# A change to a kernel

A Trainium2 kernel in raw Bass. Each change is traced through the code before it is run; then its result is given, and at the end why.

## The inputs

From the reference program:

~~~python
kernel_name = 'mk_xattn_ffn_d2_seqx_r4_3a98b7'
~~~

The reference program's inputs, by name, type and shape:

~~~text
x: float32 [4, 512, 512]
ctx_2048: float32 [4, 512, 512]
mask_BxS2_bk0: bool [4, 512]
L0_ffn_gate_w: float32 [1408, 512]
L0_ffn_up_w: float32 [1408, 512]
L0_ffn_down_w: float32 [512, 1408]
L0_ffn_gate_s: float32 [1408]
L0_ffn_up_s: float32 [1408]
L0_ffn_down_s: float32 [512]
L1_ffn_w_gate: float32 [2048, 512]
L1_ffn_w_up: float32 [2048, 512]
L1_ffn_w_down: float32 [512, 2048]
~~~

## The kernel

This version passes the check below. Parts that the changes do not touch are left out, as marked.

~~~python
import concourse.bass as bass
from concourse import mybir
from contextlib import ExitStack
T, D, B, S2 = 2048, 512, 4, 512
I0, I1 = 1408, 2048
P = 128
NT = T // P
TPB = NT // B
KD = D // P
C0, C1 = I0 // P, I1 // P
PAIRS = NT // 2
FP8_MAX, ACT_FLOOR, W_FLOOR = 448.0, 1e-4, 1e-6
Q_EPS, LN_EPS = 1e-5, 1e-5
HALF_OFFSET = 1536.0
ROUND_HALF = 2.0 ** 23 + 0x6600
ROUND_WHOLE = 2.0 ** 23 + 0x6600
# ... lines 17 to 22 left out
def fused_blocks(nc, x, ctx_t, ctx_n, mask, gate_t, up_t, down_t, gate_s, up_s, down_s,
                 wg_t, wu_t, wd_t, had512, had128, eye, half, out):
    fp32, bf16, fp16 = mybir.dt.float32, mybir.dt.bfloat16, mybir.dt.float16
# ... lines 26 to 28 left out
    AX = mybir.AxisListType
    RMAX, RADD = bass.bass_isa.ReduceOp.max, bass.bass_isa.ReduceOp.add
    with ExitStack() as ctx:
        def sb(name, shape, dt=fp32):
            return ctx.enter_context(nc.sbuf_tensor(name, shape, dt))
        def sem(name):
            return ctx.enter_context(nc.semaphore(name))
        X = sb("X", [P, NT, D])
        H512 = sb("H512", [P, KD, D], fp16)
# ... lines 38 to 47 stand in the diff
        ds_bc = sb("ds_bc", [P, D])
        one_bf = sb("one_bf", [1, P], bf16)
        ones = sb("ones", [16, P])
        one_f = ones[0:1, :]
        mbias = sb("mbias", [1, B * S2], bf16)
        vrow = sb("vrow", [1, B])
        valid = sb("valid", [P, B])
# ... lines 55 to 60 left out
        cmx = sb("cmx", [P, B, 16])
        cmx_top = sb("cmx_top", [16, B])
        cmx_diag = sb("cmx_diag", [16, B, 16])
        cinv = sb("cinv", [P, B, 16])
        csd = sb("csd", [P, B, 16])
        KB = 256
        arena = sb("arena", [P, 161 * KB])
        def cut(kb, words, dt=fp32):
            a = arena[:, int(kb * KB):int(kb * KB) + words]
            return a if dt == fp32 else a.bitcast(dt)
# ... lines 71 to 75 left out
        ctxT = cut(96, 4096).rearrange("p (e k m) -> p e k m", e=2, k=KD)
        wdq = cut(112, 4096).rearrange("p (e k m) -> p e k m", e=2, k=KD)
        a_xn = [cut(128 + 2 * u, 512) for u in range(2)]
        a_v = [cut(132 + 2 * u, 512) for u in range(2)]
        a_pow = cut(136, 512)
# ... lines 81 to 86 stand in the diff
        hh = cut(34, 2816, fp16).rearrange("p (c m) -> p c m", c=C0)
# ... lines 88 to 94 stand in the diff
        b_mark = [cut(16 + 4 * u, 1024, bf16) for u in range(2)]
        w1raw = [cut(24, 2048), cut(84, 2048)]
        Wg = cut(34, 4096, bf16).rearrange("p (k i) -> p k i", k=KD)
# ... lines 98 to 100 left out
        ctxs = cut(96, 16384).rearrange("p (e t k m) -> p e t k m", e=B, t=2, k=KD)
# ... lines 102 to 125 left out
        a_sm = sb("a_sm", [P, 2, 3, KD])
# ... lines 127 to 129 left out
        ps = ctx.enter_context(nc.psum_tensor("ps", [P, 8, 512], fp32))
        def bank(i):
            return ps[:, i, :]
        def bank4(i):
            return ps[:, i, :].rearrange("p (k m) -> p k m", k=4)
# ... lines 135 to 144 left out
        prep, ones_r, mask_r, wdq_r, eye16 = (
            sem(n) for n in ("prep", "ones_ready", "mask_ready", "wdq_ready", "eye16"))
        ds_ps, ds_r, valid_ps, valid_r = sem("ds_ps"), sem("ds_ready"), sem("valid_ps"), sem("valid_ready")
        c_amax0, c_amax, c_turned, c_top, c_all, c_small, c_scaled, c_grid = (
            sem("c_" + n) for n in ("amax0", "amax", "max_turned", "max_top", "all", "small", "scaled", "grid"))
        st_step, st_rstd = {}, {}
        for g in "abcd":
            st_step[g], st_rstd[g] = sem(g + "_stat"), sem(g + "_rstd")
        a_xn_r, a_smalls, a_v_r, a_round, a_xdq_r, a_tp, a_xT_r, a_mm, a_add = (
            sem("a_" + n) for n in ("xn_ready", "smalls", "v_ready", "rounding", "xdq_ready", "transposed", "xT_ready", "product", "added"))
        b_xn_r, b_tp, b_xh_r, b_xl_r, b_gu, b_sil_r, b_h_r, b_hh_r, b_hl_r, b_dn, b_scaled, b_add = (
            sem("b_" + n) for n in ("xn_ready", "transposed", "xh_ready", "xl_ready", "gate_up", "silu", "hidden", "hid_hi", "hid_lo", "down", "scaled", "added"))
        ctx2_in = sem("ctx2_in")
        c_xn_r, c_tp, c_xT_r, c_sc, c_neg, c_p_r, c_ptp, c_pT_r, c_ro, c_norm, c_add = (
            sem("c_" + n) for n in ("xn_ready", "transposed", "xT_ready", "scores", "neg_max", "probs", "probs_transposed", "pT_ready", "readout", "norm", "added"))
        d_xn_r, d_tp, d_xh_r, d_xl_r, d_f, d_fsm, d_fr, d_qtp, d_qT_r, d_gu, d_sil_r, d_h_r = (
            sem("d_" + n) for n in ("xn_ready", "transposed", "xh_ready", "xl_ready", "fwht", "front_smalls", "front_rounded", "q_transposed", "qT_ready", "gate_up", "silu", "hidden"))
        d_bf0, d_bfp, d_bfl = sem("d_butterfly_first"), sem("d_butterfly_pool"), sem("d_butterfly_last_tile")
        d_hl_r = sem("d_hT_low")
# ... lines 164 to 169 stand in the diff
        def tile_of(t, j):
            return t[:, bass.ds(j, 1), :].rearrange("p a d -> p (a d)")
        def wait(eng, s, v):
            if not isinstance(v, int) or v > 0:
                eng.wait_ge(s, v)
        def tiles(eng, body, lead, lag, start=None, stop=None):
# ... lines 176 to 181 left out
                    body(2 * pair + u, u)
            for k in range(end, NT + lag if stop is None else stop):
# ... lines 184 to 189 stand in the diff
            return t[:, e, :].unsqueeze(2).to_broadcast([P, 16, P])
        def at(k, n):
# ... lines 192 to 213 left out
            return w1_src[2][:, 4 * (n - 8):4 * (n - 8) + 4, :]
        @block.sync
# ... lines 216 to 222 stand in the diff
            sp.dma_start(X[:, 0, :], x_v[:, 0, :]).then_inc(x0_in[0], 16)
            for dst, src in ((mhalf[:, :], half), (I32[:, :], eye)):
                sp.dma_start(dst, src).then_inc(const_in, 16)
            sp.dma_start(X[:, 1, :], x_v[:, 1, :]).then_inc(x0_in[1], 16)
            sp.dma_start(ctxT[:, 0, 3, :], ctx_t[0][3 * P:4 * P, :]).then_inc(cT0_in[3], 16)
            sp.dma_start(X[:, 2:4, :], x_v[:, 2:4, :]).then_inc(x_in[0], 16)
# ... lines 229 to 233 left out
            sp.dma_start(H512[:, :, :], had512.rearrange("(k p) m -> p k m", p=P)).then_inc(had_in, 16)
            x_load(2)
            x_load(3)
            def w1a_load(k):
                if k >= 2:
                    sp.wait_ge(w1a_done, 3 * (k - 1))
# ... lines 240 to 251 stand in the diff
            for e in range(B):
                if e:
                    sp.wait_ge(ctx2_in, 32 * e)
                for t, src in enumerate((ctx_t, ctx_n)):
                    sp.dma_start(ctxs[:, B - 1 - e, t, :, :], src[e].rearrange("(k p) m -> p k m", p=P)).then_inc(ctx2_in, 16)
            sp.wait_ge(w1a_done, 3 * NT)
            sp.wait_ge(b_add, NT)
# ... lines 259 to 328 left out
        def _(act):
# ... lines 330 to 337 left out
            def context_back(e, b):
                act.wait_ge(c_round, rounds_by(e, b))
                for n in range(4):
                    last = nc.scalar.activation(wdq[:, e % 2, b, n * P:n * P + P], wdq[:, e % 2, b, n * P:n * P + P], ACT.Copy,
                                                scale=csd[:, e, 4 * b + n:4 * b + n + 1])
                last.then_inc(wdq_r, 1)
            def a_scale(j):
                u = j % 2
                act.wait_ge(a_smalls, 3 * j + 3)
                wait(act, a_round, 4 * j - 4)
                for b in range(KD):
                    nc.scalar.activation(a_v[u][:, b * P:b * P + P], a_xn[u][:, b * P:b * P + P], ACT.Copy,
                                         scale=a_sm[:, u, 2, b:b + 1]).then_inc(a_v_r, 1)
            def a_back(j):
                u = j % 2
                act.wait_ge(a_round, 4 * j + 4)
                wait(act, a_tp, j - 1)
                for b in range(KD):
                    nc.scalar.activation(a_xdq[u][:, b * P:b * P + P], a_q[u][:, b * P:b * P + P], ACT.Copy,
                                         scale=a_sm[:, u, 1, b:b + 1]).then_inc(a_xdq_r, 1)
            def a_evac(j):
# ... lines 359 to 367 stand in the diff
                                         accum_out=wabs[:, i, k:k + 1]).then_inc(w1a_done, 1)
            def b_evac(j):
                at = j % 4 * P
                act.wait_ge(b_tp, j + 1)
                wait(act, b_gu, C0 * (j // 2 - 1))
                nc.scalar.activation(xhT[:, :, at:at + P], bank4(2 + j % 2), ACT.Copy).then_inc(b_xh_r, 1)
            def b_silu(g, c):
                n = C0 * g + c
                act.wait_ge(b_gu, n + 1)
                wait(act, b_h_r, n - 1)
                nc.scalar.activation(b_sil[n % 2], bank(n % 2)[:, 0:2 * P], ACT.Silu, scale=gs[:, c:c + 1]).then_inc(b_sil_r, 1)
            def b_high(g, c):
                n, at = C0 * g + c, g % 2 * 2 * P
                act.wait_ge(b_h_r, n + 1)
                if c == 0:
# ... lines 383 to 434 stand in the diff
            a_scale(0)
            context_scaled(0, 1)
            context_scaled(0, 2)
            context_scaled(0, 3)
            a_scale(1)
            context_back(0, 0)
# ... lines 441 to 588 left out
        def _(dve):
# ... lines 590 to 600 left out
            def norm(g, j, u, dst, ready):
                r = room[g]
                dve.wait_ge(st_rstd[g], j + 1)
                V.tensor_scalar(dst, tile_of(X, j), mv[r][:, u, 0:1], rstd[r][:, u, :], ALU.subtract, ALU.mult).then_inc(ready, 1)
            def first_context_max(b):
                dve.wait_ge(cT0_in[b], 16)
                V.tensor_reduce(cmx[:, 0, 4 * b:4 * b + 4], ctxT[:, 0, b, :].rearrange("p (n m) -> p n m", m=P), AX.X, ALU.max,
                                apply_absolute_value=True).then_inc(c_amax0, 1)
            def context_max(e):
                dve.wait_ge(cT_in[e], 16)
# ... lines 611 to 622 stand in the diff
                w, grid = wdq[:, e % 2, b, :], ctxT[:, e % 2, b, :]
                dve.wait_ge(c_scaled, 4 * e + b + 1)
                V.tensor_scalar(grid.bitcast(i32), w.bitcast(i32), EXPONENT, None, ALU.bitwise_and).then_inc(c_grid, 1)
                dve.wait_ge(c_grid, 8 * e + 2 * b + 1)
                V.tensor_scalar(grid, grid, E4M3_LEAST, ROUND_E4M3, ALU.max, ALU.mult).then_inc(c_grid, 1)
            def context_rounding(e, b):
                w, grid = wdq[:, e % 2, b, :], ctxT[:, e % 2, b, :]
                dve.wait_ge(c_grid, 8 * e + 2 * b + 2)
                V.tensor_tensor(w, w, grid, ALU.add).then_inc(c_round, 1)
                dve.wait_ge(c_round, rounds_by(e, b) - 1)
                V.tensor_tensor(w, w, grid, ALU.subtract).then_inc(c_round, 1)
            def a_stats(j):
                if j < 2:
                    dve.wait_ge(x0_in[j], 16)
                else:
                    dve.wait_ge(x_in[j // 4], 16)
                stats("a", j, j % 2)
            def a_norm(j):
                u = j % 2
# ... lines 642 to 648 stand in the diff
                                apply_absolute_value=True).then_inc(a_smalls, 1)
                dve.wait_ge(a_smalls, n + 1)
                V.tensor_scalar(back, a, ACT_FLOOR, 1.0 / FP8_MAX, ALU.max, ALU.mult).then_inc(a_smalls, 1)
                dve.wait_ge(a_smalls, n + 2)
                V.reciprocal(to8, back).then_inc(a_smalls, 1)
            def a_grids(j):
                u, n = j % 2, 4 * j
                dve.wait_ge(a_v_r, 4 * j + 4)
                wait(dve, a_round, n)
                V.tensor_scalar(a_pow.bitcast(i32), a_v[u].bitcast(i32), EXPONENT, None, ALU.bitwise_and).then_inc(a_round, 1)
                dve.wait_ge(a_round, n + 1)
                V.tensor_scalar(a_grid, a_pow, E4M3_LEAST, ROUND_E4M3, ALU.max, ALU.mult).then_inc(a_round, 1)
            def a_rounding(j):
                u, n = j % 2, 4 * j
                dve.wait_ge(a_round, n + 2)
# ... lines 664 to 683 stand in the diff
            for b in range(KD):
                first_context_max(b)
            a_stats(1)
            context_top(0)
            a_norm(0)
            context_scales(0)
# ... lines 690 to 703 left out
            V.tensor_copy(I16[:, :], I32[:, :]).then_inc(eye16, 1)
            a_stats(2)
            a_residual(0)
            b_stats(0)
            a_norm(2)
# ... lines 709 to 717 stand in the diff
                V.tensor_scalar(mbias[:, :], mrow[:, :], 1.0, -MASKED, ALU.subtract, ALU.mult).then_inc(mask_r, 1)
            def weight_scales():
                dve.wait_ge(w1a_done, 3 * NT)
                V.tensor_reduce(wsum[:, :], wabs[:, :, :], AX.X, ALU.add).then_inc(prep, 1)
                dve.wait_ge(prep, 2)
                V.tensor_scalar(wscale[:, :], wtot[:, :], 1.0 / (D * I1), Q_EPS, ALU.mult, ALU.max).then_inc(prep, 1)
# ... lines 724 to 726 left out
            def b_hidden(g, c):
                n = C0 * g + c
                dve.wait_ge(b_sil_r, n + 1)
                wait(dve, b_hl_r, n - 1)
                V.scalar_tensor_tensor(b_h[n % 2], bank(n % 2)[:, 2 * P:4 * P], us[:, c:c + 1], b_sil[n % 2],
                                       ALU.mult, ALU.mult).then_inc(b_h_r, 1)
            def h_low(g, c):
                n, at = C0 * g + c, g % 2 * 2 * P
                dve.wait_ge(b_hh_r, n + 1)
                if c == 0:
                    wait(dve, b_dn, 2 * g - 2)
                V.tensor_tensor(hl[:, c, at:at + 2 * P], b_h[n % 2], hh[:, c, at:at + 2 * P], ALU.subtract).then_inc(b_hl_r, 1)
            def round_weights(n, u, i):
# ... lines 740 to 743 left out
                V.scalar_tensor_tensor(W1[:, bass.ds(n, 1), :].rearrange("p a w -> p (a w)"), w1raw[u], thr[:, bass.ds(i, 1)],
                                       b_mark[u], ALU.is_gt, ALU.subtract).then_inc(w1_done, 1)
            def b_down(j):
                t = j % 4
                dve.wait_ge(b_dn, j + 1)
                wait(dve, b_add, j - 1)
                V.tensor_tensor(b_tmp[t % 2], bank(6 + t % 2), ds_bc[:, :], ALU.mult).then_inc(b_scaled, 1)
# ... lines 751 to 832 stand in the diff
            def c_body(k, u):
                w = 1 - u
# ... lines 835 to 1025 left out
        def _(pe):
            M = nc.tensor.matmul
            def transposes(dst, src, eye_sb, done):
                for b in range(KD):
                    last = nc.tensor.transpose(dst[:, b, :], src[:, b * P:b * P + P], eye_sb)
                last.then_inc(done, 1)
            def a_turn(j):
# ... lines 1033 to 1062 stand in the diff
            def gate_up_b(g, c):
                n, at = C0 * g + c, g % 2 * 2 * P
                wait(pe, b_h_r, n - 1)
                for i, W in enumerate((gW, uW)):
                    order = [(part, b) for b in range(KD) for part in (xhT, xlT)]
                    if n == 0:
                        order = [(part, b) for part in (xhT, xlT) for b in range(KD)]
                    for part, b in order:
                        if n == 0 and i == 0 and b == 0:
                            pe.wait_ge(b_xh_r if part is xhT else b_xl_r, 2)
                        last = M(bank(n % 2)[:, 2 * P * i:2 * P * i + 2 * P], W[:, b, c * P:c * P + P], part[:, b, at:at + 2 * P],
                                 start=(b == 0 and part is xhT), stop=(b == KD - 1 and part is xlT))
                last.then_inc(b_gu, 1)
# ... lines 1076 to 1081 stand in the diff
                    for part in (hh, hl):
                        last = M(bank(6 + j % 2), part[:, c, at:at + P], dW[:, c, :],
# ... lines 1084 to 1123 stand in the diff
                w = 1 - u
                if on(k + 1):
                    pe.wait_ge(c_xn_r, k + 2)
                    wait(pe, c_xT_r, k)
                    transposes(bank4(w), c_xn[w], I32[:, :], c_tp)
# ... lines 1129 to 1177 left out
            def q_turn(j):
                pe.wait_ge(d_fr, j + 1)
                for b in range(KD):
                    last = nc.tensor.transpose(qT_bank[:, b, :], drh[:, b, :, 0], I16[:, :])
                last.then_inc(d_qtp, 1)
            def gate_up(k, u, n):
# ... lines 1184 to 1186 left out
                for i, W in enumerate((Wg, Wu)):
                    for b in range(KD):
                        last = M(bank(2 * (n % 2) + i), d_qT[u][:, b, :], W[:, b, D * n:D * n + D],
                                 start=(b == 0), stop=(b == KD - 1))
                last.then_inc(d_gu, 1)
            pe.wait_ge(const_in, 32)
            max_turn(0)
            pe.wait_ge(ones_r, 2)
            max_spread(0)
# ... lines 1196 to 1204 stand in the diff
            b_turn(1)
            pe.wait_ge(gu_in, 32)
            for g in range(PAIRS):
                b_group(g)
            pe.wait_ge(b_scaled, NT)
            pe.wait_ge(valid_r, 1)
# ... lines 1211 to 1345 left out
~~~

## The check

Each version is built for the chip and then run in the instruction-level simulator with its race detector on. The run must end, and the outputs must be finite and agree with the reference within bounds. A version can fail by a data race, a semaphore race, a deadlock, NaN or inf, wrong values, a read of memory that it has not written, or a refusal by the build. The simulator fills memory that was never written with NaN and refuses most reads of bytes that still belong to an earlier tile. The race detector takes semaphore waits and drains, with what follows from them, as order. Queue order serves between TensorE's matmuls and transposes, except in the row-tile case below; on another engine it does not order a compute instruction's write after an earlier compute instruction's read, whatever the distance. It also counts as data races, when nothing orders them, two engines on one PSUM bank and 32-partition quadrant, reads included; two matmuls from different row tiles of one tiling mode into one bank and quadrant; and two Pool instructions in which different Q7 cores both read or both write the same 16 partitions, the cores being counted from each operand's start partition. A wait on an engine's compute instruction covers its earlier compute instructions. Most reads of SBUF or PSUM bytes last written under another tensor's name are refused, padding included.

## Change 1, to the kernel above

~~~diff
--- before.py
+++ after.py
@@ -38,10 +38,11 @@
         I32 = sb("I32", [P, P])
         I16 = sb("I16", [P, P], fp16)
         mhalf = sb("mhalf", [P, 1])
-        bn, mv, carrier, ve, rstd = {}, {}, {}, {}, {}
+        bn, mv, carrier, ve, rstd, shift = {}, {}, {}, {}, {}, {}
         for r in ("a", "b"):
             bn[r], mv[r], carrier[r] = sb("bn_" + r, [P, 2, 6]), sb("mv_" + r, [P, 2, 2]), sb("carrier_" + r, [P, 2])
             ve[r], rstd[r] = sb("ve_" + r, [P, 2, 1]), sb("rstd_" + r, [P, 2, 1])
+            shift[r] = sb("shift_" + r, [P, 2, 1])
         room = {"a": "a", "b": "b", "c": "a", "d": "b"}
         gs = sb("gs", [P, C0])
         us = sb("us", [P, C0])
@@ -81,6 +82,8 @@
         a_grid = cut(138, 512)
         a_t = cut(140, 512)
         a_q = [cut(142 + 2 * u, 512) for u in range(2)]
+        a_qh = [cut(142 + 2 * u, 256, fp16) for u in range(2)]
+        a_xqT = [cut(150 + 2 * u, 256, fp16).rearrange("p (k m) -> p k m", k=KD) for u in range(2)]
         a_xdq = [cut(146 + 2 * u, 512) for u in range(2)]
         a_xT = [cut(150 + 2 * u, 512).rearrange("p (k m) -> p k m", k=KD) for u in range(2)]
         w1a = [cut(84 + 6 * u, 1536).rearrange("p (w m) -> p w m", w=3) for u in range(2)]
@@ -88,7 +91,8 @@
         hl = cut(45, 2816, fp16).rearrange("p (c m) -> p c m", c=C0)
         xhT = cut(56, 1024, fp16).rearrange("p (k m) -> p k m", k=KD)
         xlT = cut(60, 1024, fp16).rearrange("p (k m) -> p k m", k=KD)
-        b_xn = [cut(64 + 2 * t, 512) for t in range(4)]
+        b_xn = [cut(64 + 2 * u, 512) for u in range(2)]
+        b_xh, b_xl = ([cut(kb + u, 256, fp16) for u in range(2)] for kb in (68, 70))
         b_sil = [cut(72 + 2 * u, 256) for u in range(2)]
         b_h = [cut(76 + 2 * u, 256) for u in range(2)]
         b_tmp = [cut(80 + 2 * u, 512) for u in range(2)]
@@ -164,6 +168,10 @@
         d_htp, d_hT_r, d_y, d_Y_r, d_ysm, d_yr, d_yqtp, d_yqT_r, d_dn, d_add = (
             sem("d_" + n) for n in ("h_transposed", "hT_ready", "y_product", "odd_chunks_ready", "y_smalls", "y_rounded", "yq_transposed", "yqT_ready", "down", "added"))
         d_yq_r, d_yT = sem("d_yq_ready"), [sem("d_yT_first_half"), sem("d_yT_second_half")]
+        a_shift, b_shift = sem("a_shift"), sem("b_shift")
+        a_qT, b_hT = ([sem(f"{n}_turned{u}") for u in range(2)] for n in ("a_queue", "b_queue"))
+        a_part = sem("a_part_added")
+        c_hi_r, c_lo_r = sem("c_high"), sem("c_low")
         out_done = sem("out_done")
         x_v = x.rearrange("(t p) d -> p t d", p=P)
         out_v = out.rearrange("(t p) d -> p t d", p=P)
@@ -184,6 +192,8 @@
                 body(k, k % 2)
         def rounds_by(e, b):
             return 8 * e + 2 * b + 2
+        def context_part(e, b, low):
+            return ctxT[:, e % 2, b, :].bitcast(fp16)[:, D * low:D * low + D]
         def blocks(t, e):
             return t[:, e, :, :].rearrange("p k (n m) -> p (k n) m", m=P)
         def spread(t, e):
@@ -216,7 +226,7 @@
         def _(sp):
             def ctx_load(e):
                 if e >= 2:
-                    sp.wait_ge(wdq_r, KD * (e - 1))
+                    sp.wait_ge(a_mm, TPB * (e - 1))
                 sp.dma_start(ctxT[:, e % 2, :, :], ctx_t[e].rearrange("(k p) m -> p k m", p=P)).then_inc(cT_in[e], 16)
             def x_load(e):
                 sp.dma_start(X[:, TPB * e:TPB * e + TPB, :], x_v[:, TPB * e:TPB * e + TPB, :]).then_inc(x_in[e], 16)
@@ -240,12 +250,37 @@
                 for i in range(2):
                     sp.dma_start(w1a[k % 2][:, i, :], w1_src[i][:, k // 4, D * (k % 4):D * (k % 4) + D]).then_inc(w1a_in[k % 2], 16)
                 sp.dma_start(w1a[k % 2][:, 2, :], w1_src[2][:, k, :]).then_inc(w1a_in[k % 2], 16)
-            for k in range(NT):
-                if k == 2:
-                    ctx_load(2)
-                elif k == 5:
-                    ctx_load(3)
+            def a_turn(j):
+                u = j % 2
+                sp.wait_ge(a_round, 4 * j + 4)
+                sp.wait_ge(a_mm, j - 1)
+                sp.dma_start_transpose(a_xqT[u], a_qh[u]).then_inc(a_qT[u], 16)
+            def b_turn(j):
+                u, at = j % 2, j % 4 * P
+                sp.wait_ge(b_xh_r, j + 1)
+                wait(sp, b_gu, C0 * (j // 2 - 1))
+                sp.dma_start_transpose(xhT[:, :, at:at + P], b_xh[u]).then_inc(b_hT[u], 16)
+                sp.wait_ge(b_xl_r, j + 1)
+                sp.dma_start_transpose(xlT[:, :, at:at + P], b_xl[u]).then_inc(b_hT[u], 16)
+            def b_group(g):
+                n0, n1 = 2 * g + 2, 2 * g + 3
+                sums = (0, 0, 3, 5, 8, 10, 13, 16, 16)
+                a_turn(n0)
+                if sums[g] + 0 < sums[g + 1] and sums[g] + 0 + 2 < NT:
+                    w1a_load(sums[g] + 2)
+                a_turn(n1)
+                if sums[g] + 1 < sums[g + 1] and sums[g] + 1 + 2 < NT:
+                    w1a_load(sums[g] + 3)
+                b_turn(n0)
+                if sums[g] + 2 < sums[g + 1] and sums[g] + 2 + 2 < NT:
+                    w1a_load(sums[g] + 4)
+                b_turn(n1)
+                if g in (0, 2):
+                    ctx_load(2 + g // 2)
+            for k in range(2):
                 w1a_load(k)
+            for g in range(PAIRS - 1):
+                b_group(g)
             sp.wait_ge(mask_r, 2)
             sp.wait_ge(ds_ps, 1)
             sp.wait_ge(a_add, NT)
@@ -359,9 +394,24 @@
                 act.wait_ge(a_tp, j + 1)
                 wait(act, a_mm, j - 1)
                 nc.scalar.activation(a_xT[j % 2], bank4(4), ACT.Copy).then_inc(a_xT_r, 1)
+            def a_normal(j):
+                act.wait_ge(a_shift, j - 2)
+                wait(act, a_v_r, 4 * j - 4)
+                nc.scalar.activation(a_xn[j % 2], tile_of(X, j), ACT.Identity, bias=shift["a"][:, j % 2, :],
+                                     scale=rstd["a"][:, j % 2, :]).then_inc(a_xn_r, 1)
+            def b_normal(j):
+                u = j % 2
+                act.wait_ge(b_shift, j - 1)
+                act.wait_ge(b_xl_r, j - 1)
+                nc.scalar.activation(b_xn[u], tile_of(X, j), ACT.Identity, bias=shift["b"][:, u, :],
+                                     scale=rstd["b"][:, u, :]).then_inc(b_xn_r, 1)
+                act.wait_ge(b_xn_r, j + 1)
+                wait(act, b_hT[u], 32 * (j // 2 - 1))
+                nc.scalar.activation(b_xh[u], b_xn[u], ACT.Copy).then_inc(b_xh_r, 1)
+            def context_high(e, b):
+                act.wait_ge(wdq_r, KD * e + b + 1)
+                nc.scalar.activation(context_part(e, b, 0), wdq[:, e % 2, b, :], ACT.Copy).then_inc(c_hi_r, 1)
             def weight_sums(k):
-                if k >= NT:
-                    return
                 act.wait_ge(w1a_in[k % 2], 48 * (k // 2) + 48)
                 for i in range(3):
                     nc.scalar.activation(w1a[k % 2][:, i, :], w1a[k % 2][:, i, :], ACT.Abs,
@@ -383,52 +433,92 @@
                     wait(act, b_dn, 2 * g - 2)
                 nc.scalar.activation(hh[:, c, at:at + 2 * P], b_h[n % 2], ACT.Copy).then_inc(b_hh_r, 1)
             def b_group(g):
-                n0, n1, more = 2 * g + 2, 2 * g + 3, g + 1 < PAIRS
-                odd, e, following = g % 2 == 1, (g + 2) // 2, (g + 3) // 2
-                sums = (0, 0, 3, 5, 8, 10, 13, 16)
-                for c in range(C0):
-                    b_silu(g, c)
-                    if c >= 1:
-                        b_high(g, c - 1)
-                    if more:
-                        if c == 2:
-                            a_back(n0)
-                        if c == 4:
-                            a_evac(n0)
-                            a_scale(n1)
-                        if c == 7:
-                            a_back(n1)
-                        if c == 9:
-                            a_evac(n1)
-                        if g == 0 and c in (3, 5, 6, 9):
-                            context_scaled(1, (3, 5, 6, 9).index(c))
-                        if g == 1 and c in (3, 5):
-                            context_back(1, 2 + c // 5)
-                        if g in (3, 5) and c == 0:
-                            context_back(e, 3)
-                        if c in (0, 6, 9):
-                            k = sums[g] + (0, 6, 9).index(c)
-                            if k < sums[g + 1]:
-                                weight_sums(k)
-                    elif c == 6:
-                        act.wait_ge(valid_ps, 1)
-                        nc.scalar.activation(valid[:, :], bank(2)[:, 0:B], ACT.Copy).then_inc(valid_r, 1)
-                b_high(g, C0 - 1)
-                if more:
-                    if odd and following < B:
-                        for b in range(KD):
-                            context_scaled(following, b)
-                    elif g in (2, 4):
-                        for b in range(3):
-                            context_back(e, b)
-                    elif g == 0:
-                        context_back(1, 0)
-                    if n0 + 2 < NT:
-                        a_scale(n0 + 2)
-                    b_evac(n0)
-                    b_evac(n1)
-                    if g == 0:
-                        context_back(1, 1)
+                more, odd, e, following, n0, n1 = g + 1 < PAIRS, g % 2 == 1, (g + 2) // 2, (g + 3) // 2, 2 * g + 2, 2 * g + 3
+                sums = (0, 0, 3, 5, 8, 10, 13, 16, 16)
+                b_silu(g, 0)
+                if g in (3, 5):
+                    context_back(e, 3)
+                    context_high(e, 3)
+                if g == 0:
+                    context_high(0, 0)
+                b_silu(g, 1)
+                b_high(g, 0)
+                if g == 1:
+                    context_back(1, 2)
+                    context_high(1, 2)
+                if g == 0:
+                    context_high(0, 1)
+                b_silu(g, 2)
+                b_high(g, 1)
+                if g == 0:
+                    context_high(0, 2)
+                b_silu(g, 3)
+                b_high(g, 2)
+                if g == 1:
+                    context_back(1, 3)
+                    context_high(1, 3)
+                if g == 0:
+                    context_high(0, 3)
+                if more:
+                    a_normal(n1)
+                if g == 0:
+                    context_scaled(1, 0)
+                b_silu(g, 4)
+                b_high(g, 3)
+                if sums[g] < sums[g + 1]:
+                    weight_sums(sums[g])
+                b_silu(g, 5)
+                b_high(g, 4)
+                if more:
+                    a_scale(n1)
+                if g == 0:
+                    context_scaled(1, 1)
+                b_silu(g, 6)
+                b_high(g, 5)
+                if g == 0:
+                    context_scaled(1, 2)
+                if not more:
+                    act.wait_ge(valid_ps, 1)
+                    nc.scalar.activation(valid[:, :], bank(6)[:, 0:B], ACT.Copy).then_inc(valid_r, 1)
+                b_silu(g, 7)
+                b_high(g, 6)
+                if sums[g] + 1 < sums[g + 1]:
+                    weight_sums(sums[g] + 1)
+                b_silu(g, 8)
+                b_high(g, 7)
+                if g == 0:
+                    context_scaled(1, 3)
+                b_silu(g, 9)
+                b_high(g, 8)
+                if more:
+                    b_normal(n0)
+                b_silu(g, 10)
+                b_high(g, 9)
+                if sums[g] + 2 < sums[g + 1]:
+                    weight_sums(sums[g] + 2)
+                b_high(g, 10)
+                if more:
+                    b_normal(n1)
+                if n0 + 2 < NT:
+                    a_normal(n0 + 2)
+                    a_scale(n0 + 2)
+                if g == 0:
+                    context_back(1, 0)
+                    context_high(1, 0)
+                    context_back(1, 1)
+                    context_high(1, 1)
+                if not odd and e < B and g:
+                    context_back(e, 0)
+                    context_high(e, 0)
+                    context_back(e, 1)
+                    context_high(e, 1)
+                    context_back(e, 2)
+                    context_high(e, 2)
+                if odd and following < B:
+                    context_scaled(following, 0)
+                    context_scaled(following, 1)
+                    context_scaled(following, 2)
+                    context_scaled(following, 3)
             for b in range(KD - 1):
                 act.dma_start(ctxT[:, 0, b, :], ctx_t[0][b * P:b * P + P, :]).then_inc(cT0_in[b], 16)
             context_scaled(0, 0)
@@ -611,12 +701,12 @@
                 V.tensor_reduce(cmx[:, e, :], blocks(ctxT, e % 2), AX.X, ALU.max, apply_absolute_value=True).then_inc(c_amax, 1)
             def context_top(e):
                 dve.wait_ge(c_turned, e + 1)
-                V.tensor_reduce(cmx_top[:, e:e + 1], ps[0:16, 2, 0:P], AX.X, ALU.max).then_inc(c_top, 1)
+                V.tensor_reduce(cmx_top[:, e:e + 1], ps[0:16, 6, 0:P], AX.X, ALU.max).then_inc(c_top, 1)
                 dve.wait_ge(c_top, 2 * e + 1)
                 V.tensor_scalar(cmx_diag[:, e, :], I32[0:16, 0:16], cmx_top[:, e:e + 1], None, ALU.mult).then_inc(c_top, 1)
             def context_scales(e):
                 dve.wait_ge(c_all, e + 1)
-                V.tensor_scalar(csd[:, e, :], ps[:, 2, 256:272], W_FLOOR, 1.0 / FP8_MAX, ALU.max, ALU.mult).then_inc(c_small, 1)
+                V.tensor_scalar(csd[:, e, :], ps[:, 6, 256:272], W_FLOOR, 1.0 / FP8_MAX, ALU.max, ALU.mult).then_inc(c_small, 1)
                 dve.wait_ge(c_small, 2 * e + 1)
                 V.reciprocal(cinv[:, e, :], csd[:, e, :]).then_inc(c_small, 1)
             def context_grid(e, b):
@@ -642,7 +732,9 @@
                 wait(dve, a_v_r, 4 * j - 4)
                 wait(dve, a_xdq_r, 4 * j - 4)
                 norm("a", j, u, a_xn[u], a_xn_r)
-                n = 3 * j
+                a_smalls_of(j)
+            def a_smalls_of(j):
+                u, n = j % 2, 3 * j
                 a, back, to8 = (a_sm[:, u, i, :] for i in range(3))
                 dve.wait_ge(a_xn_r, j + 1)
                 V.tensor_reduce(a, a_xn[u].rearrange("p (b m) -> p b m", m=P), AX.X, ALU.max,
@@ -664,20 +756,41 @@
                 V.tensor_tensor(a_t, a_v[u], a_grid, ALU.add).then_inc(a_round, 1)
                 dve.wait_ge(a_round, n + 3)
                 wait(dve, a_xdq_r, 4 * j - 4)
-                V.tensor_tensor(a_q[u], a_t, a_grid, ALU.subtract).then_inc(a_round, 1)
+                if j >= 4:
+                    dve.wait_ge(a_qT[u], 16 * (j // 2 - 1))
+                V.tensor_tensor(a_q[u] if j < 2 else a_qh[u], a_t, a_grid, ALU.subtract).then_inc(a_round, 1)
             def a_residual(j):
                 dve.wait_ge(a_mm, j + 1)
                 V.tensor_tensor(tile_of(X, j), tile_of(X, j), bank(5), ALU.add).then_inc(a_add, 1)
+            def a_parts(j, half):
+                u = j % 2
+                for b in (2 * half, 2 * half + 1):
+                    if b == 0:
+                        dve.wait_ge(a_mm, j + 1)
+                    else:
+                        dve.wait_ge(a_part, 3 * (j - 2) + b)
+                    V.scalar_tensor_tensor(tile_of(X, j), bank(2 + b), a_sm[:, u, 1, b:b + 1], tile_of(X, j),
+                                           ALU.mult, ALU.add).then_inc(a_add if b == KD - 1 else a_part, 1)
+            def center(g, j, done):
+                r, u = room[g], j % 2
+                dve.wait_ge(st_rstd[g], j + 1)
+                V.scalar_tensor_tensor(shift[r][:, u, :], mv[r][:, u, 0:1], -1.0, rstd[r][:, u, :],
+                                       ALU.mult, ALU.mult).then_inc(done, 1)
             def b_stats(j):
                 dve.wait_ge(a_add, j + 1)
                 stats("b", j, j % 2)
             def b_norm(j):
                 wait(dve, b_tp, j - 3)
-                norm("b", j, j % 2, b_xn[j % 4], b_xn_r)
+                norm("b", j, j % 2, b_xn[j % 2], b_xn_r)
+            def first_low(j):
+                dve.wait_ge(b_xh_r, j + 1)
+                V.tensor_tensor(xlT[:, :, j * P:j * P + P], bank4(2 + j), xhT[:, :, j * P:j * P + P], ALU.subtract).then_inc(b_xl_r, 1)
             def b_low(j):
-                at = j % 4 * P
                 dve.wait_ge(b_xh_r, j + 1)
-                V.tensor_tensor(xlT[:, :, at:at + P], bank4(2 + j % 2), xhT[:, :, at:at + P], ALU.subtract).then_inc(b_xl_r, 1)
+                V.tensor_tensor(b_xl[j % 2], b_xn[j % 2], b_xh[j % 2], ALU.subtract).then_inc(b_xl_r, 1)
+            def context_low(e, b):
+                dve.wait_ge(c_hi_r, KD * e + b + 1)
+                V.tensor_tensor(context_part(e, b, 1), wdq[:, e % 2, b, :], context_part(e, b, 0), ALU.subtract).then_inc(c_lo_r, 1)
             V.memset(ones[:, :], 1.0).then_inc(ones_r, 1)
             V.memset(one_bf[:, :], 1.0).then_inc(ones_r, 1)
             a_stats(0)
@@ -709,9 +822,9 @@
             b_norm(0)
             a_residual(1)
             b_stats(1)
-            b_low(0)
+            first_low(0)
             b_norm(1)
-            b_low(1)
+            first_low(1)
             def mask_rows():
                 dve.wait_ge(row_in, 64)
                 V.tensor_reduce(vrow[:, :], mrow[:, :].rearrange("p (e m) -> p e m", e=B), AX.X, ALU.max).then_inc(mask_r, 1)
@@ -751,82 +864,128 @@
                 dve.wait_ge(b_scaled, j + 1)
                 V.tensor_tensor(tile_of(X, j), tile_of(X, j), b_tmp[t % 2], ALU.add).then_inc(b_add, 1)
             def b_group(g):
-                n0, n1, more = 2 * g + 2, 2 * g + 3, g + 1 < PAIRS
-                odd, e, following = g % 2 == 1, (g + 2) // 2, (g + 3) // 2
-                for c in range(C0):
-                    if c == 0 and g:
-                        b_down(2 * g - 1)
-                    b_hidden(g, c)
-                    if c >= 1:
-                        h_low(g, c - 1)
-                    if more:
-                        if c == 0:
-                            a_grids(n0)
-                        if c == 1:
-                            a_rounding(n0)
-                        if c == 2:
-                            a_stats(n1)
-                        if c == 3:
-                            a_norm(n1)
-                        if c == 5:
-                            a_grids(n1)
-                        if c == 6:
-                            a_rounding(n1)
-                        if c == 7:
-                            a_residual(n0)
-                            b_stats(n0)
-                        if c == 9:
-                            b_norm(n0)
-                        if g == 0:
-                            if c == 0:
-                                context_top(1)
-                            if c == 2:
-                                context_scales(1)
-                            if c == 4:
-                                context_grid(1, 0)
-                            if c == 8:
-                                context_rounding(1, 0)
-                            if c == 10:
-                                context_grid(1, 1)
-                        elif g == 1 and c in (2, 4):
-                            context_rounding(1, 1 + c // 2)
-                        elif not odd and e < B:
-                            if c in (4, 6, 8):
-                                context_grid(e, c // 2 - 2)
-                                context_rounding(e, c // 2 - 2)
-                        if odd and following < B:
-                            if c == 6:
-                                context_max(following)
-                            if c == 9:
-                                context_top(following)
-                        if g == 6 and c == 6:
-                            mask_rows()
-                    elif c == 2:
-                        weight_scales()
-                h_low(g, C0 - 1)
+                more, odd, e, following, n0, n1 = g + 1 < PAIRS, g % 2 == 1, (g + 2) // 2, (g + 3) // 2, 2 * g + 2, 2 * g + 3
+                if more:
+                    a_grids(n0)
+                    a_rounding(n0)
+                if g:
+                    b_down(2 * g - 1)
+                b_hidden(g, 0)
+                if g == 0:
+                    context_top(1)
+                if g in (3, 5):
+                    context_low(e, 3)
+                if g == 1:
+                    context_rounding(1, 2)
+                    context_rounding(1, 3)
+                if g == 0:
+                    context_low(0, 0)
+                b_hidden(g, 1)
+                h_low(g, 0)
+                if g == 0:
+                    context_low(0, 1)
+                    context_low(0, 2)
+                if more:
+                    a_stats(n1)
+                if g == 1:
+                    context_low(1, 2)
+                b_hidden(g, 2)
+                h_low(g, 1)
+                if g == 0:
+                    context_scales(1)
+                    context_low(0, 3)
+                if more:
+                    center("a", n1, a_shift)
+                if g == 1:
+                    context_low(1, 3)
+                if not more:
+                    weight_scales()
+                b_hidden(g, 3)
+                h_low(g, 2)
+                if more:
+                    a_smalls_of(n1)
+                if not odd and e < B and g:
+                    context_grid(e, 0)
+                    context_rounding(e, 0)
+                b_hidden(g, 4)
+                h_low(g, 3)
+                if g == 0:
+                    context_grid(1, 0)
+                if more:
+                    a_parts(n0, 0)
+                b_hidden(g, 5)
+                h_low(g, 4)
+                if more:
+                    a_grids(n1)
+                if not odd and e < B and g:
+                    context_grid(e, 1)
+                    context_rounding(e, 1)
+                if more:
+                    a_parts(n0, 1)
+                b_hidden(g, 6)
+                h_low(g, 5)
+                if more:
+                    b_stats(n0)
+                    a_rounding(n1)
+                if g == 6:
+                    mask_rows()
+                b_hidden(g, 7)
+                h_low(g, 6)
+                if odd and following < B:
+                    context_max(following)
+                if g == 0:
+                    context_rounding(1, 0)
+                b_hidden(g, 8)
+                h_low(g, 7)
+                if more:
+                    center("b", n0, b_shift)
+                if odd and following < B:
+                    context_top(following)
+                if not odd and e < B and g:
+                    context_grid(e, 2)
+                    context_rounding(e, 2)
+                b_hidden(g, 9)
+                h_low(g, 8)
+                if more:
+                    a_parts(n1, 0)
+                    b_low(n0)
+                if g == 0:
+                    context_grid(1, 1)
+                b_hidden(g, 10)
+                h_low(g, 9)
+                if more:
+                    a_parts(n1, 1)
+                h_low(g, 10)
                 if odd and following < B:
                     context_scales(following)
                 if more:
-                    a_residual(n1)
                     b_stats(n1)
-                    if n0 + 2 < NT:
-                        a_stats(n0 + 2)
-                    b_norm(n1)
-                    if n0 + 2 < NT:
-                        a_norm(n0 + 2)
-                    if g == 0:
-                        context_rounding(1, 1)
-                        dve.wait_ge(ds_r, 1)
-                    elif not odd and e < B:
-                        context_grid(e, 3)
-                    b_low(n0)
+                if n0 + 2 < NT:
+                    a_stats(n0 + 2)
+                if more:
+                    center("b", n1, b_shift)
+                if n0 + 2 < NT:
+                    center("a", n0 + 2, a_shift)
+                if more:
                     b_low(n1)
+                if n0 + 2 < NT:
+                    a_smalls_of(n0 + 2)
+                if g == 0:
+                    context_rounding(1, 1)
+                    context_grid(1, 2)
+                    context_grid(1, 3)
+                    context_low(1, 0)
+                    context_low(1, 1)
+                if not odd and e < B and g:
+                    context_grid(e, 3)
+                    context_rounding(e, 3)
+                    context_low(e, 0)
+                    context_low(e, 1)
+                    context_low(e, 2)
+                if g == 0:
+                    dve.wait_ge(ds_r, 1)
+                if more:
                     b_down(2 * g)
-                    if g == 0:
-                        context_grid(1, 2)
-                        context_grid(1, 3)
-                    elif not odd and e < B:
-                        context_rounding(e, 3)
             context_max(1)
             for g in range(PAIRS):
                 b_group(g)
@@ -1033,30 +1192,41 @@
                 pe.wait_ge(a_xdq_r, 4 * j + 4)
                 wait(pe, a_xT_r, j)
                 transposes(bank4(4), a_xdq[j % 2], I32[:, :], a_tp)
-            def a_product(j):
-                e, u = j // 4, j % 2
+            def first_product(j):
                 pe.wait_ge(a_xT_r, j + 1)
                 wait(pe, a_add, j)
                 for b in range(KD):
-                    if e == 0 or j % 4 == 0:
-                        pe.wait_ge(wdq_r, KD * e + b + 1)
-                    last = M(bank(5), a_xT[u][:, b, :], wdq[:, e % 2, b, :], start=(b == 0), stop=(b == KD - 1))
+                    if j == 0:
+                        pe.wait_ge(wdq_r, b + 1)
+                    last = M(bank(5), a_xT[j][:, b, :], wdq[:, 0, b, :], start=(b == 0), stop=(b == KD - 1))
+                last.then_inc(a_mm, 1)
+            def a_product(j):
+                e, u = j // 4, j % 2
+                pe.wait_ge(a_qT[u], 16 * (j // 2))
+                pe.wait_ge(a_add, j)
+                for b in range(KD):
+                    if j == 2 or j % 4 == 0:
+                        pe.wait_ge(c_lo_r, KD * e + b + 1)
+                    for low in range(2):
+                        last = M(bank(2 + b), a_xqT[u][:, b, :], context_part(e, b, low), start=(low == 0), stop=(low == 1))
                 last.then_inc(a_mm, 1)
             def max_turn(e):
                 if e == 0:
                     pe.wait_ge(c_amax0, KD)
                 else:
                     pe.wait_ge(c_amax, e)
-                nc.tensor.transpose(ps[0:16, 2, 0:P], cmx[:, e, :], I32[:, :]).then_inc(c_turned, 1)
+                if e >= 2:
+                    pe.wait_ge(b_scaled, 4 * e - 7)
+                nc.tensor.transpose(ps[0:16, 6, 0:P], cmx[:, e, :], I32[:, :]).then_inc(c_turned, 1)
             def max_spread(e):
                 pe.wait_ge(c_top, 2 * e + 2)
-                M(ps[:, 2, 256:272], ones[:, :], cmx_diag[:, e, :], start=True, stop=True).then_inc(c_all, 1)
+                M(ps[:, 6, 256:272], ones[:, :], cmx_diag[:, e, :], start=True, stop=True).then_inc(c_all, 1)
             def b_turn(j):
                 pe.wait_ge(b_xn_r, j + 1)
                 wait(pe, b_xl_r, j - 1)
-                if j % 2 == 0:
-                    pe.wait_ge(c_small, 2 * (1 if j == 2 else min((j + 4) // 4, B - 1) if j else 0) + 2)
-                transposes(bank4(2 + j % 2), b_xn[j % 4], I32[:, :], b_tp)
+                if j == 0:
+                    pe.wait_ge(c_small, 2)
+                transposes(bank4(2 + j % 2), b_xn[j % 2], I32[:, :], b_tp)
             def fill_wait(spare, n):
                 for _ in range(n):
                     M(bank(spare)[:, 0:P], I32[:, :], I32[:, :], start=True, stop=True)
@@ -1076,6 +1246,8 @@
             def b_down(j):
                 g, at = j // 2, j % 4 * P
                 wait(pe, b_scaled, j - 1)
+                if j == 0 or j % 4 == 2 and (j + 6) // 4 < B:
+                    pe.wait_ge(c_small, 2 * max((j + 6) // 4, 1) + 2)
                 for c in range(C0):
                     if j % 2 == 0:
                         pe.wait_ge(b_hl_r, C0 * g + c + 1)
@@ -1084,40 +1256,41 @@
                                  start=(c == 0 and part is hh), stop=(c == C0 - 1 and part is hl))
                 last.then_inc(b_dn, 1)
             def b_group(g):
-                n0, n1, more = 2 * g + 2, 2 * g + 3, g + 1 < PAIRS
-                odd, following = g % 2 == 1, (g + 3) // 2
+                more, odd, following, n0, n1 = g + 1 < PAIRS, g % 2 == 1, (g + 3) // 2, 2 * g + 2, 2 * g + 3
                 if g:
-                    pe.wait_ge(b_xl_r, 2 * g + 2)
-                for c in range(C0):
-                    gate_up_b(g, c)
-                    if more:
-                        if c == 4:
-                            a_turn(n0)
-                        if c == 6:
-                            a_product(n0)
-                        if g == 0 and c == 2:
-                            max_spread(1)
-                        if c == 9:
-                            a_turn(n1)
-                        if c == 10:
-                            a_product(n1)
-                        if g == 0 and c == 0:
-                            max_turn(1)
-                        if odd and following < B and c == 8:
-                            max_turn(following)
-                        if odd and following < B and c == 10:
-                            max_spread(following)
-                    elif c == 4:
-                        pe.wait_ge(mask_r, 2)
-                        M(bank(2)[:, 0:B], one_f, vrow[:, :], start=True, stop=True).then_inc(valid_ps, 1)
+                    for u in range(2):
+                        pe.wait_ge(b_hT[u], 32 * g)
+                gate_up_b(g, 0)
+                if g == 0:
+                    max_turn(1)
+                gate_up_b(g, 1)
+                gate_up_b(g, 2)
+                if g == 0:
+                    max_spread(1)
+                gate_up_b(g, 3)
+                gate_up_b(g, 4)
+                if not more:
+                    pe.wait_ge(mask_r, 2)
+                    M(bank(6)[:, 0:B], one_f, vrow[:, :], start=True, stop=True).then_inc(valid_ps, 1)
+                if more:
+                    a_product(n0)
+                gate_up_b(g, 5)
+                gate_up_b(g, 6)
+                gate_up_b(g, 7)
+                gate_up_b(g, 8)
+                if odd and following < B:
+                    max_turn(following)
+                if more:
+                    a_product(n1)
+                gate_up_b(g, 9)
+                gate_up_b(g, 10)
+                if odd and following < B:
+                    max_spread(following)
                 if g == 0:
                     pe.wait_ge(dn_in, 16)
                     pe.wait_ge(ds_r, 1)
                 b_down(2 * g)
-                if more:
-                    b_turn(n0)
-                    b_turn(n1)
-                else:
+                if not more:
                     c_body(-1, 1)
                 b_down(2 * g + 1)
             def c_body(k, u):
@@ -1196,9 +1369,9 @@
             pe.wait_ge(row_in, 64)
             M(bank(7), one_f, ds_row[:, :], start=True, stop=True).then_inc(ds_ps, 1)
             a_turn(0)
-            a_product(0)
+            first_product(0)
             a_turn(1)
-            a_product(1)
+            first_product(1)
             pe.wait_ge(eye16, 1)
             b_turn(0)
             fill_wait(0, 12)
~~~

### Trace

1. Hunks in order.
   - `shift_a`/`shift_b` [P,2,1] are added.
   - fp16 cuts `a_qh` (142+2u) and `a_xqT` (150+2u) alias `a_q` and `a_xT`.
   - `b_xn` shrinks to two slots at 64 and 66; `b_xh` sits at 68/69 and `b_xl` at 70/71.
   - Semaphores `a_shift`, `b_shift`, `a_queue_turned*`, `b_queue_turned*`, `a_part`, `c_hi_r`, `c_lo_r` are added, and `context_part` views `ctxT` as fp16 halves.
   - SP: `ctx_load` waits on `a_mm`; `a_turn`/`b_turn` become DMA transposes and weight loads are interleaved.
   - ACT: `a_normal`, `b_normal`, `context_high`; `b_group` is rewritten.
   - DVE: context maxima move to bank 6; `a_smalls_of`, `a_parts`, `center`, `first_low`, `b_low`, `context_low`; the `a_rounding` target changes; `b_group` is rewritten.
   - PE: `first_product`, products into banks 2 to 5, max work and `valid` in bank 6; `b_group` is rewritten.

2. Do the new cuts fit? 256 words hold 512 fp16, which is KD × 128. `b_xl[1]` ends at 72, where `b_sil` begins. All cuts belong to the one tensor `arena`, so no name changes. The sizes agree.

3. Do the shift counts match? `a_norm(2)` stays in the DVE prologue, so `center("a", 3, ...)` is the first and leaves `a_shift` at 1. `a_normal(3)` waits for `j - 2` = 1. For b, `center("b", 2, ...)` leaves 1 and `b_normal(2)` waits for `j - 1` = 1. Could `rstd` and `shift` be overwritten before ACT reads them? `a_stats(j+2)` follows `a_smalls_of(j)`, which waits for `a_xn_r` at j+1, ACT's own completion. For b, `b_stats(j+2)` follows `b_low(j)`, which waits for `b_xh_r`. Both slots are protected.

4. Bank 6 now holds context maxima and down products. `b_down(0)` waits for `c_small` at 4, so `context_scales(1)` has finished reading. `max_turn(2)` waits for `b_scaled` at 4·2−7 = 1, the read of tile 0's product. `b_down(2)` waits for `c_small` at 6 and `b_down(6)` for 8. In the last group the `valid` matmul follows `gate_up_b(7, 4)`, whose `b_h_r` wait covers `b_down(12)` on DVE. The later `gate_up_b(7, 10)` waits for hidden chunk 8, which needs the silu that ACT issues after its `valid` read. Bank 6 is ordered.

5. Banks 2 to 5 at product 2: banks 2 and 3 were read by `first_low` and the ACT evacuations. PE waits for `b_xl_r` at 2 in `gate_up_b(0, 0)`, and `first_low` itself waited for `b_xh_r`. Bank 4's reader is covered by `a_xT_r`, and bank 5's by `pe.wait_ge(a_add, j)`. No conflict appears there.

6. SP weight loads: groups 1 to 6 load 2–4, 5–6, 7–9, 10–11, 12–14 and 15. Load 2 in group 1 waits for `w1a_done` 3, raised by `weight_sums(0)` in ACT's group 1 after chunk 3. All 16 loads are issued and their buffers are released first. The transposes are all issued from SP, one stream, so the Trainium skill's DMA page warning about two transposing streams in flight together does not apply.

7. Group 0 context chain: DVE `context_low(0, 3)` waits for `c_hi_r` 4. ACT raises it after `b_silu(0, 3)` and `b_high(0, 2)`, which need hidden chunks 1 and 2 (through PE and directly). DVE has already issued `b_hidden(0, 2)`. No cycle there. `ctx_load(2)` waits for `a_mm` 4, the last product that reads `ctxT` slot 0.

8. Which calls were removed with the old ACT `b_group`? Among others, `a_back(n0)`, `a_evac(n0)`, `a_back(n1)` and `a_evac(n1)` are gone, along with PE's in-loop `a_turn`. `a_back` is the printed code's only producer of `a_xdq_r`: `scale=a_sm[:, u, 1, b:b + 1]).then_inc(a_xdq_r, 1)`, four increments per tile. The old loop began at n0 = 2, so what lies before it serves tiles 0 and 1. PE's remaining `a_turn(0)` and `a_turn(1)` want `4 * j + 4`, that is 4 and 8. After this change the count therefore tops out at 8.

9. Who still waits on `a_xdq_r`? `a_norm` is now called for tiles 0 to 2 only, with `4 * j - 4` at most 4. In `a_rounding`, however, the line `wait(dve, a_xdq_r, 4 * j - 4)` remains as context just above the new `if j >= 4:`. It is not guarded by `j < 4`. Running it:
   - j = 2 waits for 4, reached by `a_back(0)`.
   - j = 3 waits for 8, reached by `a_back(1)`.
   - j = 4 waits for 12. Nothing raises the count past 8.
   Helper `wait` issues `wait_ge` for any positive integer, so it does not skip this one.

10. Could an unprinted line add the missing increments? Parts of ACT's prologue and Pool's stream are left out, and they are unchanged. In the passing version the total was 4 per tile from `a_back`, and PE read each `a_xdq` tile after exactly `4 * j + 4`. An unseen extra `a_back(2)` would have run twice beside the old loop's call. Unchanged lines thus leave no plausible source for 12.

11. Consequence: DVE's `b_group(1)` opens with `a_grids(4)` and `a_rounding(4)`, and stops at the wait for 12 ahead of the subtract, before `b_hidden(1, 0)`. PE can run `gate_up_b(1, 0)` and `gate_up_b(1, 1)`, whose `b_h_r` waits of 10 and 11 were met in group 0. `gate_up_b(1, 2)` needs 12 and stops. ACT stops after at most `b_silu(1, 1)`, in `b_high(1, 0)`. SP's `a_turn(4)` waits for `a_round` 20, which the blocked subtract would have supplied. Every engine of this loop is stuck.

12. Is anything met earlier? The b path in group 0: `b_normal(2)` waits for `b_xl_r` 1, releasing `b_xn[0]`; `b_xh` and `b_xl` are fresh, and SP's transposes wait for their producers. `a_qh[0]` overwrites `a_q[0]` after `a_xdq_r` 4. The `a_xqT[0]` transpose waits for `a_mm` 1, the last reader of `a_xT[0]`. `a_parts` chains each bank's add through `a_part`. No unordered pair was found before group 1. The transpose's source is 2-byte, lands in SBUF and is issued from SP, as the DMA page of the Trainium skill requires.

13. Weighing: the unmet wait for 12 on `a_xdq_r` in `a_rounding(4)` is certain on every schedule, because its only producer is no longer called after tile 1. Nothing found in group 0 precedes it. The forecast is a hang in pair group 1.

Verdict before the run: it deadlocks (chance of passing: 4 in 100).

### Result

The version deadlocked.

~~~text
DeadlockException: Deadlock detected!
simulate(): machine quiescent with 58 timeline(s) still parked — deadlock:
  core 0 I-2595: parked on SemWait { wait: SyncWait { sync_type: semaphore, id: 156, ant_name: Some("a_xdq_ready"), wait_mode: sem_ge_imm, wait_value: Some(12), wait_reg: None }, receive_overhead_ns: 11 }
  core 0 I-403: parked on SemWait { wait: SyncWait { sync_type: semaphore, id: 144, ant_name: Some("a_stat"), wait_mode: sem_ge_imm, wait_value: Some(24), wait_reg: None }, receive_overhead_ns: 35 }
  core 0 I-5278: parked on SemWait { wait: SyncWait { sync_type: semaphore, id: 167, ant_name: Some("b_hidden"), wait_mode: sem_ge_imm, wait_value: Some(12), wait_reg: None }, receive_overhead_ns: 29 }
[cut]
~~~

## Trying a fix

Steps 8 and 9 found this fault: the message's park on `a_xdq_ready` for 12 is `a_rounding(4)`, against a count ending at 8. Its `a_stat` 24 and `b_hidden` 12 parks are followers; the list is cut. Only tiles 2 and 3 overwrite bytes that `a_back` read last.

~~~diff
--- before.py
+++ after.py
@@ -756,6 +756,7 @@
                 V.tensor_tensor(a_t, a_v[u], a_grid, ALU.add).then_inc(a_round, 1)
                 dve.wait_ge(a_round, n + 3)
-                wait(dve, a_xdq_r, 4 * j - 4)
-                if j >= 4:
+                if j < 4:
+                    wait(dve, a_xdq_r, 4 * j - 4)
+                else:
                     dve.wait_ge(a_qT[u], 16 * (j // 2 - 1))
                 V.tensor_tensor(a_q[u] if j < 2 else a_qh[u], a_t, a_grid, ALU.subtract).then_inc(a_round, 1)
~~~

Tiles 2 and 3 still wait for `a_back` to leave the shared bytes, at counts 4 and 8; from tile 4 the only reader of `a_qh[u]` is the transpose, covered by `a_qT[u]`. The printed counts of `c_lo_r`, `b_hT`, `a_part`, `c_small` and `w1a_done` close through all eight groups. The risk is a fault in groups 1 to 7 or in left-out Pool lines that the hang hid. Chance of passing: 85 in 100.

The patched version passed the check.

The run confirms that the hang came from the stale wait and that groups 1 to 7 hid no second fault under this check; the patched version was not run on a chip. The patch cures the fault: tiles 2 and 3 keep their order behind `a_back`, and later tiles keep the transpose wait. It gives up no overlap and no part of the change. That the `a_stat` park is a follower rested on left-out code; the run bears it out.

## Why change 1 failed

The deciding rule, from the code, is that a `wait_ge` is met only if enough increments are made. Before the change, the `a_back` calls supplied four for every tile, so the same helper line was always satisfied and kept each `a_q` slot until it had been read. A chip would be harmed too: the Trainium skill's hang page lists unsatisfiable semaphore waits as a cause (not run).

The trace in hindsight. The forecast was right, by the real cause. Steps 8 and 9 decided it, and both hold. Step 11's PE value also holds: `gate_up_b(1, 2)` is n = 13 and waits for n - 1. Step 10 rested on left-out prologue lines by inference; the message settles that doubt.

To carry over. When a change moves work off a path and deletes calls that increment a semaphore, recount every remaining wait on it, including waits inside unchanged helper lines, against the increments still made.
